# A change to a kernel

A Trainium2 kernel in raw Bass. Each change is traced through the code before it is run; then its result is given, and at the end why.

## The inputs

From the reference program:

~~~python
kernel_name = 'mk_flamingo_gated_d2_seqx_r4_393e32'
~~~

The reference program's inputs, by name, type and shape:

~~~text
x: float32 [2, 512, 256]
ctx_1024: float32 [2, 1024, 256]
mask_BxS2_ff1: float32 [2, 1024]
mask_BxS2_ik0: int32 [2, 1024]
g_xattn: float32 [2]
g_ffn: float32 [2]
L0_xattn_cos: float32 [1024, 32]
L0_xattn_sin: float32 [1024, 32]
L0_xattn_ln_lat_g: float32 [256]
L0_xattn_ln_lat_b: float32 [256]
L0_xattn_ln_ctx_g: float32 [256]
L0_xattn_ln_ctx_b: float32 [256]
L0_xattn_Wq: float32 [256, 1024]
L0_xattn_Wkv: float32 [256, 2048]
L0_xattn_Wo: float32 [1024, 256]
L0_xattn_bo: float32 [256]
L0_ffn_clip_x: float32 [1]
L0_ffn_clip_down: float32 [1]
L0_ffn_w_gate: float32 [704, 256]
L0_ffn_w_up: float32 [704, 256]
L0_ffn_w_down: float32 [256, 704]
L1_xattn_Wq: float32 [256, 256]
L1_xattn_bq: float32 [256]
L1_xattn_Wk: float32 [256, 256]
L1_xattn_bk: float32 [256]
L1_xattn_Wv: float32 [256, 256]
L1_xattn_bv: float32 [256]
L1_xattn_Wo: float32 [256, 256]
L1_xattn_bo: float32 [256]
L1_ffn_kernel: float32 [256, 256]
L1_ffn_bias: float32 [256]
L1_ffn_a: float32 [256, 16]
L1_ffn_b: float32 [16, 256]
~~~

## The kernel

This version passes the check below. Parts that the changes do not touch are left out, as marked.

~~~python
from contextlib import ExitStack
import concourse.bass as bass
from concourse import mybir
F32 = mybir.dt.float32
F32R = mybir.dt.float32r
BF16 = mybir.dt.bfloat16
I32 = mybir.dt.int32
ALU = mybir.AluOpType
ACT = mybir.ActivationFunctionType
AX = mybir.AxisListType
ABSMAX = bass.bass_isa.ReduceOp.absmax
P = 128
D = 256
KC = D // P
NB = 2
S = 512
SK = 1024
QT = S // P
KT = SK // P
NT = NB * QT
# ... lines 21 to 40 left out
def f32(ap):
    return ap.bitcast(F32)
class Steps:
    def __init__(self, engine, semaphore):
        self.engine, self.semaphore, self.count = engine, semaphore, 0
    def step(self, instruction):
        instruction.then_inc(self.semaphore, 1)
        self.count += 1
        return self.count
    def done(self, count=None):
        self.engine.wait_ge(self.semaphore, self.count if count is None else count)
# ... lines 52 to 54 left out
def largest_magnitude(dve, steps, out, least, x):
    steps.step(dve.tensor_reduce(out, x, AX.X, ALU.max))
    steps.link(dve.tensor_reduce(least, x, AX.X, ALU.min))
    steps.link(dve.scalar_tensor_tensor(out=out, in0=least, scalar=-1.0, in1=out, op0=ALU.mult, op1=ALU.max))
def allocate(nc, ctx, tag):
    def sb(name, shape, dt=F32):
        return ctx.enter_context(nc.sbuf_tensor(f"{tag}_{name}", shape, dt))
    def ps(name, shape, dt=F32):
        return ctx.enter_context(nc.psum_tensor(f"{tag}_{name}", shape, dt))
    def sem(name):
        return ctx.enter_context(nc.semaphore(f"{tag}_{name}"))
# ... lines 66 to 80 left out
def prepare(nc, A, K):
    with ExitStack() as ctx:
# ... lines 83 to 116 left out
        s_bias, s_bias_out = sem("bias"), sem("bias_out")
# ... lines 118 to 133 left out
        def _(sp):
            for half in range(2):
                t = slice(half * CT // 2, (half + 1) * CT // 2)
                sp.dma_start(ctx_rows[:, t, :], A["ctx"][half].rearrange("(t p) d -> p t d", p=P)) \
                    .then_inc(s_load["ctx"], 16)
            for b in range(NB):
                sp.dma_start(K["x"][:, b * QT:(b + 1) * QT, :], A["x"][b].rearrange("(t p) d -> p t d", p=P)) \
# ... lines 141 to 144 left out
            sp.wait_ge(s_bias, 1)
            for h in range(4):
                for row, part in enumerate((bias_hi, bias_lo)):
                    sp.dma_start(K["key_bias"][:, row, h, :], f32(part)).then_inc(s_bias_out, 16)
# ... lines 149 to 158 left out
        def _(act):
# ... lines 160 to 179 left out
            for c, (kind, index) in enumerate(chunks):
# ... lines 181 to 191 left out
                else:
                    if kind == "lat" and index == (0, 0):
                        act.wait_ge(s_bias, 1)
# ... lines 195 to 215 left out
        def _(dve):
# ... lines 217 to 242 left out
            dve.tensor_tensor(bias_lo, bias, f32(bias_hi), ALU.subtract).then_inc(s_bias, 1)
# ... lines 244 to 306 left out
def attend_rotary(nc, A, K, W):
    with ExitStack() as ctx:
# ... lines 309 to 313 left out
        keys = [[sb(f"keys{b}{h}", [P, SK], F32R) for h in range(2)] for b in range(2)]
# ... lines 315 to 329 left out
        scores = [ps(f"scores{i}", [P, 2 * S]) for i in range(2)]
# ... lines 331 to 339 left out
        s_scores, s_exp, s_clip = sem("scores"), sem("exp"), sem("clip")
# ... lines 341 to 346 left out
        def each_section(engine, section):
            for b in range(NB):
                section(0, b, True)
            with engine.Fori(1, PAIRS - 1) as pair:
# ... lines 351 to 359 left out
        def _(sp):
# ... lines 361 to 365 left out
            def spread_queries(n, parity):
                sp.wait_ge(s_qs, n + 1)
                for h in range(2):
                    rows = slice(h * DH0, (h + 1) * DH0)
                    for src, dst in ((qs_hi, q_hi), (qs_lo, q_lo)):
                        for half in range(2):
                            sp.dma_start(f32(dst[parity][h][half * DH0:(half + 1) * DH0, :]), f32(src[rows, :])) \
                                .then_inc(s_qdma, 16)
            def spread_keys(n, parity, c):
                pos = slice(c * S, (c + 1) * S)
                sp.wait_ge(s_ks, 2 * n + c + 1)
                for h in range(2):
                    rows = slice(h * DH0, (h + 1) * DH0)
                    for half, src in enumerate((k_hi, k_lo)):
                        sp.dma_start(f32(keys[parity][h][half * DH0:(half + 1) * DH0, pos]), f32(src[rows, pos])) \
# ... lines 381 to 407 left out
        def _(pe):
# ... lines 409 to 430 left out
            def score(n, b, kt):
                u = KT * n + kt
                pe.wait_ge(s_exp, u + 1)
                for h in range(2):
                    k_tile = keys[b][h][:, kt * P:(kt + 1) * P]
                    out = scores[kt % 2][:, h * S:(h + 1) * S]
# ... lines 437 to 482 left out
        def _(act):
# ... lines 484 to 512 left out
            def section(pair, b, more):
                n = 2 * pair + b
                for kt in range(KT):
# ... lines 516 to 522 left out
                    act.activation(probs[kt % 4][:, :], scores[kt % 2][:, :], ACT.Exp, scale=DH0 ** -0.5) \
# ... lines 524 to 554 left out
        def _(dve):
# ... lines 556 to 587 left out
            def invert(n, part):
                dve.wait_ge(s_den, n + 2)
                half = slice(part * S // 2, (part + 1) * S // 2)
                if part == 0:
                    dve.wait_ge(s_norm, n + 1)
                dve.reciprocal(rden[:, half], den[:, half]).then_inc(s_rden, 1)
# ... lines 594 to 644 left out
def load_feed_weights(engine, A, W):
    for i, w in enumerate((A["w_gate"], A["w_up"])):
        engine.dma_start(W["rows"][i][:, 0:FT - 1, :], w[0:(FT - 1) * P, :].rearrange("(t p) d -> p t d", p=P)) \
            .then_inc(W["s_w"][i], 16)
        engine.dma_start(W["rows"][i][0:FLAST, FT - 1, :], w[(FT - 1) * P:FF, :]).then_inc(W["s_w"][i], 16)
# ... lines 650 to 685 left out
        def _(sp):
            sp.dma_start(w[:, :, :], A["wo"].rearrange("(i p) n -> p i n", p=P)).then_inc(s_w, 16)
            for i in range(4):
                at = slice(i * TOK // 4, (i + 1) * TOK // 4)
                sp.dma_start(rows_t[:, :, at], K["attended_t"].rearrange("(i p) t -> p i t", p=P)[:, :, at]) \
                    .then_inc(s_rows[i], 16)
            sp.dma_start(W["rows"][2][:, :, :], A["w_down"].rearrange("(o p) i -> p o i", p=P)) \
                .then_inc(W["s_w"][2], 16)
            sp.dma_start(bo[:, :], A["bo"].partition_broadcast(P)).then_inc(s_bo, 16)
        @block.tensor
        def _(pe):
            pe.wait_ge(s_w, 16)
            for t in range(NT):
                pe.wait_ge(s_rows[t // 2], 16)
                for i in range(INNER // P):
                    mm = pe.matmul(mm_ps[t][:, :], rows_t[:, i, t * P:(t + 1) * P], w[:, i, :],
                                   start=i == 0, stop=i == INNER // P - 1)
                mm.then_inc(s_mm, 1)
        @block.vector
        def _(dve):
            quantise_weights(dve, Steps(dve, s_dve), W)
            dve.wait_ge(s_bo, 16)
            for t in range(NT):
                dve.wait_ge(s_mm, t + 1)
                if t >= 2:
                    dve.wait_ge(s_out, t - 1)
                dve.tensor_tensor(part[:, t % 2, :], mm_ps[t][:, :], bo[:, :], ALU.add).then_inc(s_part, 1)
                dve.wait_ge(s_part, t + 1)
                dve.scalar_tensor_tensor(out=K["x"][:, t, :], in0=part[:, t % 2, :], scalar=K["gates"][:, 0:1],
                                         in1=K["x"][:, t, :], op0=ALU.mult, op1=ALU.add).then_inc(s_out, 1)
MAX_ROWS = 96
SPLIT_PARTS = (("keys_hi", "queries_hi"), ("keys_hi", "queries_lo"), ("keys_lo", "queries_hi"),
               ("keys_lo", "queries_lo"))
MASKED_INITS = 12
MAX_INITS = 2
def masked_tiles(nc, ctx):
    sb, ps, sem = allocate(nc, ctx, "mk")
    M = {"keys": [sb(f"keys{b}", [P, 4, SK], F32R) for b in range(2)],
         "queries": [sb(f"queries{b}", [P, 4, S], F32R) for b in range(2)],
         "max_queries": [sb(f"max_queries{b}", [MAX_ROWS, 4, S], F32R) for b in range(2)],
         "values": [sb(f"values{b}", [P, KT, 4, 2, DH1]) for b in range(2)],
         "s_init": sem("init"), "s_bias": sem("bias"), "s_max_init": sem("max_init"),
         "s_keys": [[sem(f"keys{b}{i}") for i in range(2)] for b in range(2)],
         "s_max_keys": [[sem(f"max_keys{b}{i}") for i in range(2)] for b in range(2)]}
    return M
def masked_constants(pool, M, which):
    parts = []
    for b in range(NB):
        parts += [(M["max_queries"][b][64:MAX_ROWS, :, :], 0.0), (M["keys"][b][64:P, :, :], 0.0),
                  (M["max_queries"][b][64:66, :, :], 1.0), (M["keys"][b][96:98, :, :], 1.0),
                  (M["queries"][b][64:P, :, :], 0.0), (M["queries"][b][64:66, :, :], 1.0)]
    for i in which:
        part, value = parts[i]
        pool.memset(f32(part), value).then_inc(M["s_init"], 1)
        pool.wait_ge(M["s_init"], i + 1)
def head_rows(K, name, quad):
    return K[name].rearrange("(g h d) s -> d g h s", h=4, d=DH1)[:, quad]
def load_keys(engine, K, tile, semaphore, quad, b, i):
    for row, (k, _) in enumerate(SPLIT_PARTS):
        engine.dma_start(f32(tile[row * DH1:(row + 1) * DH1, :, i * S:(i + 1) * S]),
                         head_rows(K, k, quad)[:, :, b * SK + i * S:b * SK + (i + 1) * S]).then_inc(semaphore, 16)
def load_queries(engine, K, tile, semaphore, quad, b):
# ... lines 748 to 759 stand in the diff
        w_int, w_scale = W["int"], W["scale"]
        gate_t = sb("gate_t", [P, KC, FT * P], BF16)
        up_t = sb("up_t", [P, KC, FT * P], BF16)
        down_t = sb("down_t", [P, FT, D], BF16)
        down_scale = sb("down_scale", [P, D])
        diag = sb("diag", [P, KC, P])
        ident_bf = sb("ident_bf", [P, P], BF16)
        x_norm = sb("x_norm", [P, NT, D])
        x_int = sb("x_int", [P, NT, D], BF16)
        x_t = sb("x_t", [P, KC, TOK], BF16)
        silu = sb("silu", [P, 2, S])
        hidden = sb("hidden", [P, FT, TOK])
        h_int = sb("h_int", [P, FT, TOK], BF16)
        magnitude = sb("magnitude", [P, 2, S])
        h_max = sb("h_max", [P, FT * NB])
        stats = sb("stats", [P, NT, 6])
        mv = sb("mv", [P, NT, 2])
        rstd = sb("rstd", [P, NT])
        small = sb("small", [P, 12])
        row_scale = sb("row_scale", [P, 2, FT])
        part = sb("part", [P, 2, D])
        tr = [ps(f"tr{i}", [P, 2 * S], BF16) for i in range(2)]
        gu = [[ps(f"gu{i}{j}", [P, S]) for j in range(2)] for i in range(2)]
        mm_ps = [ps(f"mm{i}", [P, D]) for i in range(2)]
        s_dve, s_var, s_std = sem("dve"), sem("var"), sem("std")
        s_ident, s_xint, s_hint = sem("ident"), sem("xint"), sem("hint")
        s_tr, s_evac, s_diag, s_bcast = sem("tr"), sem("evac"), sem("diag"), sem("bcast")
        s_sig, s_abs, s_hmax = sem("sig"), sem("abs"), sem("hmax")
        s_amax, s_all = sem("amax"), sem("all")
        s_scaled, s_gate, s_up, s_silu, s_hidden = sem("scaled"), sem("gate"), sem("up"), sem("silu"), sem("hidden")
        s_mm, s_part, s_out, s_zero = sem("mm"), sem("part"), sem("out"), sem("zero")
        SIG, XMAX, XSC, XINV, HMAX, HSC, HINV, OSC = range(0, 8)
        w_chunks = [("gate", t) for t in range(0, FT, 2)] + [("up", t) for t in range(0, FT, 2)] \
            + [("down", t) for t in range(0, FT, 2)]
        x_chunks = [("x", (k, b)) for k in range(KC) for b in range(NB)]
        chunks = w_chunks + x_chunks
        def rows_of(t):
            return P if t < FT - 1 else FLAST
# ... lines 798 to 805 stand in the diff
                pool.memset(part, 0.0).then_inc(s_zero, 1)
                pool.wait_ge(s_zero, i + 1)
            for n, dst in enumerate((XMAX, HMAX)):
                masked_constants(pool, M, range(n * MASKED_INITS // 2, (n + 1) * MASKED_INITS // 2))
                pool.wait_ge(s_amax, n + 1)
                pool.partition_all_reduce(small[:, dst:dst + 1], small[:, 8 + n:9 + n], P, ABSMAX).then_inc(s_all, 1)
                pool.wait_ge(s_all, n + 1)
        @block.scalar
        def _(act):
            act.wait_ge(s_var, 1)
            act.activation(rstd[:, :], rstd[:, :], ACT.Sqrt).then_inc(s_std, 1)
            act.activation(small[:, 10:12], K["clips"][:, :], ACT.Sigmoid).then_inc(s_sig, 1)
            for c in range(len(chunks)):
                kind, index = chunks[c]
                act.wait_ge(s_tr, c + 1)
                if kind in ("gate", "up"):
                    dst = (gate_t if kind == "gate" else up_t)[:, :, index * P:(index + 2) * P]
                    src = tr[c % 2][:, 0:4 * P].rearrange("p (k t) -> p k t", k=KC)
                elif kind == "down":
                    dst = down_t[:, index:index + 2, :].rearrange("p t d -> p (t d)")
                    src = tr[c % 2][:, 0:4 * P]
                else:
                    k, b = index
                    dst, src = x_t[:, k, b * S:(b + 1) * S], tr[c % 2][:, 0:S]
                act.activation(dst, src, ACT.Copy).then_inc(s_evac, 1)
            act.wait_ge(s_scaled, 1)
            def magnitude_of(j):
                t, b = j // NB, j % NB
                r = slice(0, rows_of(t))
                act.wait_ge(s_hidden, j + 1)
                if j >= 2:
                    act.wait_ge(s_hmax, j - 1)
                act.activation(magnitude[r, b, :], hidden[r, t, b * S:(b + 1) * S], ACT.Abs).then_inc(s_abs, 1)
            for t in range(FT):
                for b in range(NB):
                    j = NB * t + b
                    r = slice(0, rows_of(t))
                    act.wait_ge(s_gate, j + 1)
                    if j >= 2:
                        act.wait_ge(s_hidden, j - 1)
                    act.activation(silu[r, b, :], gu[b][0][r, :], ACT.Silu, scale=row_scale[r, 0, t:t + 1]) \
                        .then_inc(s_silu, 1)
                    if j >= 1:
                        magnitude_of(j - 1)
            magnitude_of(FT * NB - 1)
        @block.vector
        def _(dve):
            steps = Steps(dve, s_dve)
            def to_integers(x, y, inverse):
                steps.link(dve.tensor_scalar(x, x, inverse, MAGIC, ALU.mult, ALU.add))
                steps.link(dve.tensor_scalar(x, x, MAGIC + 127.0, MAGIC - 128.0, ALU.min, ALU.max))
                steps.link(dve.tensor_scalar(y, x, MAGIC, None, ALU.subtract))
            layer_norm_statistics(dve, None, steps, K["x"], NT, stats, mv, rstd, s_var, s_std)
            dve.tensor_copy(ident_bf[:, :], K["ident"][:, :]).then_inc(s_ident, 1)
            dve.wait_ge(s_zero, 2)
            for o in range(KC):
                dve.tensor_scalar(diag[:, o, :], K["ident"][:, :], w_scale[:, 2, o:o + 1], None, ALU.mult) \
                    .then_inc(s_diag, 1)
            dve.wait_ge(s_std, 1)
            layer_norm_rows(dve, steps, K["x"], x_norm, NT, mv, rstd)
            flat = x_norm[:, :, :].rearrange("p t d -> p (t d)")
            largest_magnitude(dve, steps, small[:, 8:9], small[:, XINV:XINV + 1], flat)
            dve.sem_inc(s_amax, 1)
# ... lines 869 to 880 left out
            def reduce_magnitude(j):
                r = slice(0, rows_of(j // NB))
                dve.wait_ge(s_abs, j + 1)
                dve.tensor_reduce(h_max[r, j:j + 1], magnitude[r, j % NB, :], AX.X, ALU.max).then_inc(s_hmax, 1)
# ... lines 885 to 898 left out
            steps.link(dve.tensor_reduce(small[:, 9:10], h_max[:, :], AX.X, ALU.max))
# ... lines 900 to 917 left out
        def _(pe):
            def turn(c):
# ... lines 920 to 922 left out
                for i in range(4):
# ... lines 924 to 931 left out
                    else:
                        k, b = index
                        src = x_int[:, b * QT + i, k * P:(k + 1) * P]
                        out = tr[c % 2][:, i * P:(i + 1) * P]
                    mm = pe.transpose(out, src, ident_bf[:, :])
                mm.then_inc(s_tr, 1)
            pe.wait_ge(s_ident, 1)
            for c in range(len(w_chunks)):
                turn(c)
            pe.wait_ge(s_diag, 2)
            for o in range(KC):
                mm = pe.matmul(mm_ps[0][:, o * P:(o + 1) * P], K["ones"][:, :], diag[:, o, :], start=True, stop=True)
            mm.then_inc(s_bcast, 1)
            pe.wait_ge(s_xint, 1)
            for c in range(len(w_chunks), len(chunks)):
                turn(c)
            pe.wait_ge(s_evac, len(chunks))
            for t in range(FT):
                for b in range(NB):
                    j = NB * t + b
                    r = slice(0, rows_of(t))
                    if j >= 2:
                        pe.wait_ge(s_silu, j - 1)
                        pe.wait_ge(s_hidden, j - 1)
                    for i, (w, s) in enumerate(((gate_t, s_gate), (up_t, s_up))):
                        for k in range(KC):
                            mm = pe.matmul(gu[b][i][r, :], w[:, k, t * P:t * P + rows_of(t)], x_t[:, k, b * S:(b + 1) * S],
                                           start=k == 0, stop=k == KC - 1)
                        mm.then_inc(s, 1)
            for t in range(NT):
                pe.wait_ge(s_hint, t // QT + 1)
                if t >= 1:
                    pe.wait_ge(s_part, t)
                else:
                    pe.wait_ge(s_part, 1)
                for f in range(FT):
                    n = rows_of(f)
                    mm = pe.matmul(mm_ps[t % 2][:, :], h_int[0:n, f, t * P:(t + 1) * P], down_t[0:n, f, :],
                                   start=f == 0, stop=f == FT - 1)
                mm.then_inc(s_mm, 1)
def query_second(nc, A, K, M):
    with ExitStack() as ctx:
        sb, ps, sem = allocate(nc, ctx, "q2")
        x_norm = sb("x_norm", [P, NT, D])
        x_t = sb("x_t", [P, KC, TOK])
        w_rows = sb("w_rows", [P, KC, D])
        w_t = sb("w_t", [P, KC, D])
        bq = sb("bq", [P, KC])
        stats = sb("stats", [P, NT, 6])
        mv = sb("mv", [P, NT, 2])
        rstd = sb("rstd", [P, NT])
        q = sb("q", [P, 2, S])
        q_hi = sb("q_hi", [P, KC * NB, S], F32R)
        q_lo = sb("q_lo", [P, KC * NB, S], F32R)
        tr = [ps(f"tr{i}", [P, S]) for i in range(4)]
        mm_ps = [ps(f"mm{i}", [P, S]) for i in range(2)]
        s_w, s_dve, s_var, s_std, s_rows = sem("w"), sem("dve"), sem("var"), sem("std"), sem("rows")
        s_tr, s_evac, s_mm, s_q, s_split, s_out = sem("tr"), sem("evac"), sem("mm"), sem("q"), sem("split"), sem("out")
        chunks = [("w", 0)] + [("x", (k, b)) for b in range(NB) for k in range(KC)]
        block = ctx.enter_context(nc.Block())
        @block.gpsimd
        def _(pool):
            for b in range(NB):
                pool.memset(f32(M["max_keys"][b][64:MAX_ROWS, :, :]), 0.0).then_inc(M["s_max_init"], 1)
                pool.wait_ge(M["s_max_init"], b + 1)
        @block.sync
# ... lines 998 to 1005 stand in the diff
                for part, dram in ((q_hi, K["queries_hi"]), (q_lo, K["queries_lo"])):
                    sp.dma_start(dram[o * P:(o + 1) * P, b * S:(b + 1) * S], f32(part[:, j, :])).then_inc(s_out, 16)
            sp.wait_ge(s_out, 32 * KC * NB)
        @block.tensor
        def _(pe):
            for c, (kind, index) in enumerate(chunks):
                if kind == "w":
                    pe.wait_ge(s_w, 32)
                else:
                    pe.wait_ge(s_rows, index[1] + 1)
                if c >= 4:
                    pe.wait_ge(s_evac, c - 3)
                for i in range(4):
                    if kind == "w":
                        src = w_rows[:, i % 2, (i // 2) * P:(i // 2 + 1) * P]
                    else:
                        k, b = index
                        src = x_norm[:, b * QT + i, k * P:(k + 1) * P]
                    mm = pe.transpose(tr[c % 4][:, i * P:(i + 1) * P], src, K["ident"][:, :])
                mm.then_inc(s_tr, 1)
            for j in range(KC * NB):
                b, o = j // KC, j % KC
                pe.wait_ge(s_evac, 1 + KC * (b + 1))
                if j >= 2:
                    pe.wait_ge(s_q, j - 1)
                for k in range(KC):
                    mm = pe.matmul(mm_ps[j % 2][:, :], w_t[:, k, o * P:(o + 1) * P], x_t[:, k, b * S:(b + 1) * S],
                                   start=k == 0, stop=k == KC - 1)
                mm.then_inc(s_mm, 1)
        @block.scalar
        def _(act):
            act.wait_ge(s_var, 1)
            act.activation(rstd[:, :], rstd[:, :], ACT.Sqrt).then_inc(s_std, 1)
            for c, (kind, index) in enumerate(chunks):
                act.wait_ge(s_tr, c + 1)
                if kind == "w":
                    dst = w_t[:, :, :].rearrange("p k o -> p (k o)")
                else:
                    k, b = index
                    dst = x_t[:, k, b * S:(b + 1) * S]
                act.activation(dst, tr[c % 4][:, :], ACT.Copy).then_inc(s_evac, 1)
        @block.vector
        def _(dve):
            steps = Steps(dve, s_dve)
            layer_norm_statistics(dve, None, steps, K["x"], NT, stats, mv, rstd, s_var, s_std)
            dve.wait_ge(s_std, 1)
            layer_norm_rows(dve, steps, K["x"], x_norm, NT, mv, rstd)
            dve.sem_inc(s_rows, NB)
            dve.wait_ge(s_w, 32)
            for j in range(KC * NB):
                o = j % KC
                dve.wait_ge(s_mm, j + 1)
                if j >= 2:
                    dve.wait_ge(s_split, j - 1)
                dve.tensor_scalar(q[:, j % 2, :], mm_ps[j % 2][:, :], bq[:, o:o + 1], DH1 ** -0.5, ALU.add, ALU.mult) \
                    .then_inc(s_q, 1)
                dve.wait_ge(s_q, j + 1)
                steps.link(dve.tensor_copy(q_hi[:, j, :], q[:, j % 2, :]))
                dve.tensor_tensor(q_lo[:, j, :], q[:, j % 2, :], f32(q_hi[:, j, :]), ALU.subtract).then_inc(s_split, 1)
# ... lines 1065 to 1070 stand in the diff
            M[n] for n in ("keys", "queries", "max_queries", "values", "max_keys"))
        probs = [sb(f"probs{i}", [P, 2 * S]) for i in range(4)]
        halves = sb("halves", [P, QT * 4, 2])
        row_max = sb("row_max", [P, QT, 4])
        neg = sb("neg", [P, QT, 2, 4])
        neg_t = sb("neg_t", [8, S])
        out_t = sb("out_t", [P, S])
        rden = sb("rden", [P, QT, 4])
        scores = [ps(f"scores{i}", [P, 2 * S]) for i in range(2)]
        half_ps = [ps(f"half{i}", [P, S]) for i in range(2)]
        acc = ps("acc", [P, S])
        aux = ps("aux", [P, S])
        s_keys, s_max_keys = M["s_keys"], M["s_max_keys"]
        s_max_queries = [sem(f"max_queries{b}") for b in range(2)]
        s_queries = [sem(f"queries{b}") for b in range(2)]
        s_half, s_red, s_max, s_neg_hi, s_neg, s_turn_max, s_neg_t, s_negdma = (
            sem("half"), sem("red"), sem("max"), sem("neg_hi"), sem("neg"), sem("turn_max"), sem("neg_t"),
            sem("negdma"))
        s_scores, s_exp, s_av, s_values = sem("scores"), sem("exp"), sem("av"), sem("values")
        s_out_t, s_turned, s_rden, s_norm = sem("out_t"), sem("turned"), sem("rden"), sem("norm")
        block = ctx.enter_context(nc.Block())
        def each_section(engine, section):
            for b in range(NB):
                section(0, b)
            with engine.Fori(1, QUADS - 1) as quad:
                for b in range(NB):
                    section(quad, b)
            for b in range(NB):
                section(QUADS - 1, b)
        def after(quad, b, ahead):
            return not isinstance(quad, int) or 2 * quad + b + ahead < 2 * QUADS
        def first(quad, b):
# ... lines 1103 to 1109 stand in the diff
        @block.sync
        def _(sp):
            for b in range(NB):
                load_queries(sp, K, max_queries[b], s_max_queries[b], 0, b)
                if b == 0:
                    load_queries(sp, K, queries[0], s_queries[0], 0, 0)
            def section(quad, b):
                n = 2 * quad + b
                sp.wait_ge(s_scores, 16 * n + 1)
                if after(quad, b, 2):
                    load_queries(sp, K, max_queries[b], s_max_queries[b], quad + 1, b)
                    load_keys(sp, K, max_keys[b], s_max_keys[b][0], quad + 1, b, 0)
                if after(quad, b, 1):
                    load_queries(sp, K, queries[1 - b], s_queries[1 - b], quad + b, 1 - b)
                    if not first(quad, b):
                        for i in range(2):
                            load_keys(sp, K, keys[1 - b], s_keys[1 - b][i], quad + b, 1 - b, i)
                if after(quad, b, 2):
                    load_keys(sp, K, max_keys[b], s_max_keys[b][1], quad + 1, b, 1)
            each_section(sp, section)
        @block.tensor
        def _(pe):
            def half_chunk(n, quad, b, j):
                half, h, qt = j // HALF, j // QT % 4, j % QT
                if j == 0:
                    pe.wait_ge(s_max_queries[b], 64 * (quad + 1))
                if j % HALF == 0:
                    pe.wait_ge(s_max_keys[b][half], 64 * (quad + 1))
                pe.wait_ge(s_red, HALVES * n + j + 1)
                pe.matmul(half_ps[j % 2][:, :], max_queries[b][:, h, qt * P:(qt + 1) * P],
                          max_keys[b][:, h, half * S:(half + 1) * S], start=True, stop=True).then_inc(s_half, 1)
            def turn_max(n):
                pe.wait_ge(s_neg, n + 1)
                if not isinstance(n, int) or n > 0:
                    pe.wait_ge(s_norm, n)
                for qt in range(QT):
                    mm = pe.transpose(aux[0:8, qt * P:(qt + 1) * P],
                                      neg[:, qt, :, :].rearrange("p a h -> p (a h)"), K["ident"][:, :])
                mm.then_inc(s_turn_max, 1)
            def score(n, b, kt, hh):
                pe.wait_ge(s_exp, 16 * n + 2 * kt + hh + 1)
                for h in range(2):
                    mm = pe.matmul(scores[hh][:, h * S:(h + 1) * S],
                                   keys[b][:, 2 * hh + h, kt * P:(kt + 1) * P], queries[b][:, 2 * hh + h, :],
                                   start=True, stop=True)
                mm.then_inc(s_scores, 1)
            def attend(n, b, kt):
                pe.wait_ge(s_exp, 16 * n + 2 * kt + 2 + 2)
                if kt == 0:
                    pe.wait_ge(s_values, n + 1)
                    pe.wait_ge(s_out_t, n + 1)
                for h in range(4):
                    mm = pe.matmul(acc[32 * h:32 * h + 32, :],
                                   values[b][:, kt, h, :, :].rearrange("p a d -> p (a d)"),
                                   probs[(2 * kt + h // 2) % 4][:, (h % 2) * S:(h % 2 + 1) * S],
                                   start=kt == 0, stop=kt == KT - 1)
                mm.then_inc(s_av, 1)
            def turn_output(n, last=False):
                pe.wait_ge(s_out_t, n + 2)
                pe.wait_ge(s_norm, n + 1)
                if not last:
                    pe.wait_ge(s_neg_t, n + 2)
                for qt in range(QT):
                    mm = pe.transpose(aux[:, qt * P:(qt + 1) * P], out_t[:, qt * P:(qt + 1) * P], K["ident"][:, :])
# ... lines 1174 to 1185 stand in the diff
                pe.wait_ge(s_negdma, 16 * n + 16)
                for kt in range(KT):
                    maxima = maxima_at(quad, b, kt)
                    def some(count):
                        for _ in range(min(count, len(maxima))):
                            ahead, j = maxima.pop(0)
                            half_chunk(n + ahead, quad + (b + ahead) // 2, (b + ahead) % 2, j)
                    if kt % 4 == 0:
                        pe.wait_ge(s_keys[b][kt // 4], 64 * (quad + 1))
                    share = len(maxima) // 4
                    score(n, b, kt, 0)
                    some(share)
                    score(n, b, kt, 1)
                    some(share)
                    if kt > 0:
# ... lines 1201 to 1207 stand in the diff
                        turn_max(n + 1)
            each_section(pe, section)
            attend(2 * QUADS - 1, 1, KT - 1)
            turn_output(2 * QUADS - 1, last=True)
        @block.scalar
        def _(act):
            act.sem_inc(s_exp, 2)
            act.sem_inc(s_out_t, 1)
            def place_max(n, b):
                act.wait_ge(s_turn_max, n + 1)
                act.activation(neg_t[:, :], aux[0:8, :], ACT.Copy).then_inc(s_neg_t, 1)
                act.wait_ge(s_neg_t, n + 1)
                act.dma_start(f32(queries[b][MAX_ROWS:MAX_ROWS + 2, :, :]), neg_t[:, :]).then_inc(s_negdma, 16)
            def output_out(n):
                act.wait_ge(s_av, 8 * n + 8 + 2)
                act.wait_ge(s_turned, n + 1)
                act.activation(out_t[:, :], acc[:, :], ACT.Copy).then_inc(s_out_t, 1)
            place_max(0, 0)
            def section(quad, b):
                n = 2 * quad + b
                for kt in range(KT):
                    for hh in range(2):
                        act.wait_ge(s_scores, 16 * n + 2 * kt + hh + 1)
                        act.wait_ge(s_av, 8 * n + kt + 1)
                        act.activation(probs[(2 * kt + hh) % 4][:, :], scores[hh][:, :], ACT.Exp).then_inc(s_exp, 1)
                    if kt == 0 and not first(quad, b):
                        output_out(n - 1)
                    if kt == 4 and after(quad, b, 1):
                        act.wait_ge(s_negdma, 16 * n + 16)
                        place_max(n + 1, 1 - b)
            each_section(act, section)
            output_out(2 * QUADS - 1)
        @block.gpsimd
        def _(pool):
            pool.sem_inc(s_av, 2)
            for b in range(NB):
                pool.memset(values[b][:, :, :, 1, :], 1.0).then_inc(M["s_init"], 1)
                pool.wait_ge(M["s_init"], MASKED_INITS + 1 + b)
            def stage_values(quad, b, last_av):
                pool.wait_ge(s_av, last_av)
                pool.tensor_copy(values[b][:, :, :, 0, :],
                                 K["v1"].rearrange("p t (g h d) -> p g t h d", h=4, d=DH1)[:, quad, b * KT:(b + 1) * KT]) \
                    .then_inc(s_values, 1)
            stage_values(0, 0, 2)
            def section(quad, b):
                if after(quad, b, 1):
                    stage_values(quad + b, 1 - b, 8 * (2 * quad + b) + 2)
            each_section(pool, section)
        @block.vector
        def _(dve):
            dve.sem_inc(s_red, 2)
            dve.sem_inc(s_norm, 1)
            def reduce_half(n, j):
                half, h, qt = j // HALF, j // QT % 4, j % QT
                dve.wait_ge(s_half, HALVES * n + j + 1)
                dve.tensor_reduce(halves[:, qt * 4 + h, half:half + 1], half_ps[j % 2][:, :], AX.X, ALU.max) \
                    .then_inc(s_red, 1)
            def negate_max(n, first_one=False):
                dve.wait_ge(s_red, HALVES * n + HALVES + 2)
                if not first_one:
                    dve.wait_ge(s_turn_max, n)
                dve.tensor_reduce(row_max[:, :, :].rearrange("p t h -> p (t h)"), halves[:, :, :], AX.X, ALU.max) \
                    .then_inc(s_max, 1)
                dve.wait_ge(s_max, n + 1)
                dve.tensor_scalar(neg[:, :, 0, :].bitcast(F32R), row_max[:, :, :], -1.0, None, ALU.mult) \
                    .then_inc(s_neg_hi, 1)
                dve.wait_ge(s_neg_hi, n + 1)
                dve.scalar_tensor_tensor(out=neg[:, :, 1, :].bitcast(F32R), in0=row_max[:, :, :], scalar=-1.0,
                                         in1=neg[:, :, 0, :], op0=ALU.mult, op1=ALU.subtract).then_inc(s_neg, 1)
            def normalise(n, quad, b):
                dve.wait_ge(s_turned, n + 2)
                turned = aux[:, :].rearrange("p (t h c) -> p t h c", t=QT, h=4)
                dve.wait_ge(s_norm, n + 1)
                dve.reciprocal(rden[:, :, :], turned[:, :, :, DH1]).then_inc(s_rden, 1)
                dve.wait_ge(s_rden, n + 1)
                for qt in range(QT):
                    last = dve.tensor_tensor(
# ... lines 1285 to 1293 stand in the diff
                    for ahead, j in maxima_at(quad, b, kt):
                        reduce_half(n + ahead, j)
                    if kt == 2 and not first(quad, b):
                        normalise(n - 1, quad - 1 + b, 1 - b)
                    if kt == 3 and after(quad, b, 1):
                        negate_max(n + 1)
            each_section(dve, section)
            normalise(2 * QUADS - 1, QUADS - 1, 1)
def finish(nc, A, K):
    with ExitStack() as ctx:
        sb, ps, sem = allocate(nc, ctx, "fin")
        w_rows = sb("w_rows", [P, KC, D])
        w_t = sb("w_t", [P, KC, D])
        rows_t = sb("rows_t", [P, KC, TOK])
        bo = sb("bo", [P, D])
        kern = sb("kern", [P, KC, D])
        lora_a = sb("lora_a", [P, KC, RANK])
        lora_b = sb("lora_b", [RANK, D])
        lora_t = sb("lora_t", [RANK, TOK])
        ff_bias = sb("ff_bias", [P, D])
        part = sb("part", [P, 2, D])
        x_norm = sb("x_norm", [P, NT, D])
        x_t = sb("x_t", [P, KC, TOK])
        y = sb("y", [P, NT, D])
        stats = sb("stats", [P, NT, 6])
        mv = sb("mv", [P, NT, 2])
        rstd = sb("rstd", [P, NT])
        small = sb("small", [P, 4])
        tr = [ps(f"tr{i}", [P, S]) for i in range(4)]
        mm_ps = [ps(f"mm{i}", [P, D]) for i in range(2)]
        low = [ps(f"low{i}", [RANK, S]) for i in range(2)]
        s_w, s_kern, s_load, s_dve, s_var, s_std, s_rows = (
            sem("w"), sem("kern"), sem("load"), sem("dve"), sem("var"), sem("std"), sem("rows"))
        s_tr, s_evac, s_mm, s_part, s_out = sem("tr"), sem("evac"), sem("mm"), sem("part"), sem("out")
        s_low, s_low_t, s_amax, s_all, s_wint, s_store = (
            sem("low"), sem("low_t"), sem("amax"), sem("all"), sem("wint"), sem("store"))
        chunks = [("w", (0, 0))] + [("attn", (k, b)) for b in range(NB) for k in range(KC)] \
            + [("x", (k, b)) for b in range(NB) for k in range(KC)]
        block = ctx.enter_context(nc.Block())
        @block.sync
        def _(sp):
            sp.dma_start(w_rows[:, :, :], A["wo1"].rearrange("(o p) i -> p o i", p=P)).then_inc(s_w, 16)
            sp.dma_start(kern[:, :, :], A["kern"].rearrange("(k p) n -> p k n", p=P)).then_inc(s_kern, 16)
            sp.dma_start(bo[:, :], A["bo1"].partition_broadcast(P)).then_inc(s_load, 16)
            sp.dma_start(ff_bias[:, :], A["ff_bias"].partition_broadcast(P)).then_inc(s_load, 16)
            sp.dma_start(lora_a[:, :, :], A["lora_a"].rearrange("(k p) n -> p k n", p=P)).then_inc(s_load, 16)
            sp.dma_start(lora_b[:, :], A["lora_b"]).then_inc(s_load, 16)
            for t in range(NT):
                sp.wait_ge(s_out, NT + t + 1)
                sp.dma_start(A["out"][t // QT, (t % QT) * P:(t % QT + 1) * P, :], y[:, t, :]).then_inc(s_store, 16)
            sp.wait_ge(s_store, 16 * NT)
        @block.gpsimd
        def _(pool):
            pool.wait_ge(s_amax, 1)
            pool.partition_all_reduce(small[:, 1:2], small[:, 0:1], P, ABSMAX).then_inc(s_all, 1)
        @block.tensor
        def _(pe):
            def turn(c):
                kind, (k, b) = chunks[c]
                if c >= 4:
                    pe.wait_ge(s_evac, c - 3)
                for i in range(4):
                    if kind == "w":
                        src = w_rows[:, i % 2, (i // 2) * P:(i // 2 + 1) * P]
                    else:
                        src = (K["attn_rows"] if kind == "attn" else x_norm)[:, b * QT + i, k * P:(k + 1) * P]
# ... lines 1360 to 1364 left out
            for t in range(NT):
                pe.wait_ge(s_evac, 1 + KC * (t // QT + 1))
# ... lines 1367 to 1383 left out
            for t in range(NT):
                pe.wait_ge(s_low_t, t // QT + 1)
# ... lines 1386 to 1443 left out
def gated_cross_attention(nc, A):
    with ExitStack() as ctx:
        K = {}
# ... lines 1447 to 1449 left out
        for name, shape in (("keys_hi", [D, CTOK]), ("keys_lo", [D, CTOK]), ("queries_hi", [D, TOK]),
                            ("queries_lo", [D, TOK]), ("attended_t", [INNER, TOK]), ("key_bias", [NB, 2, 4, SK])):
# ... lines 1452 to 1463 left out
        with ExitStack() as second:
            M = masked_tiles(nc, second)
            feed_quantised(nc, A, K, M, W)
            M["max_keys"] = [second.enter_context(nc.sbuf_tensor(f"mk_max_keys{b}", [MAX_ROWS, 4, SK], F32R))
                             for b in range(2)]
            query_second(nc, A, K, M)
            attend_masked(nc, A, K, M)
# ... lines 1471 to 1495 left out
~~~

## The check

Each version is built for the chip and then run in the instruction-level simulator with its race detector on. The run must end, and the outputs must be finite and agree with the reference within bounds. A version can fail by a data race, a semaphore race, a deadlock, NaN or inf, wrong values, a read of memory that it has not written, or a refusal by the build. The simulator fills memory that was never written with NaN and refuses most reads of bytes that still belong to an earlier tile. The race detector takes semaphore waits and drains, with what follows from them, as order. Queue order serves between TensorE's matmuls and transposes, except in the row-tile case below; on another engine it does not order a compute instruction's write after an earlier compute instruction's read, whatever the distance. It also counts as data races, when nothing orders them, two engines on one PSUM bank and 32-partition quadrant, reads included; two matmuls from different row tiles of one tiling mode into one bank and quadrant; and two Pool instructions in which different Q7 cores both read or both write the same 16 partitions, the cores being counted from each operand's start partition. A wait on an engine's compute instruction covers its earlier compute instructions. Most reads of SBUF or PSUM bytes last written under another tensor's name are refused, padding included.

## Change 1, to the kernel above

~~~diff
--- before.py
+++ after.py
@@ -748,12 +748,13 @@
     for row, (_, q) in enumerate(SPLIT_PARTS):
         engine.dma_start(f32(tile[row * DH1:(row + 1) * DH1, :, :]),
                          head_rows(K, q, quad)[:, :, b * S:(b + 1) * S]).then_inc(semaphore, 16)
-def first_keys(engine, K, M, name):
+def first_keys(engine, K, M, name, constants, count):
     for b in range(NB):
-        tile = M[name][b]
         for i in range(2):
-            load_keys(engine, K, tile, M[f"s_{name}"][b][i], 0, b, i)
-        engine.dma_start(f32(tile[64:66, :, :]), K["key_bias"][b]).then_inc(M["s_bias"], 16)
+            load_keys(engine, K, M[name][b], M[f"s_{name}"][b][i], 0, b, i)
+    engine.wait_ge(constants, count)
+    for b in range(NB):
+        engine.dma_start(f32(M[name][b][64:66, :, :]), K["key_bias"][b]).then_inc(M["s_bias"], 16)
 def feed_quantised(nc, A, K, M, W):
     with ExitStack() as ctx:
         sb, ps, sem = allocate(nc, ctx, "ffq")
@@ -798,8 +799,7 @@
         block = ctx.enter_context(nc.Block())
         @block.sync
         def _(sp):
-            sp.wait_ge(M["s_init"], MASKED_INITS)
-            first_keys(sp, K, M, "keys")
+            first_keys(sp, K, M, "keys", M["s_init"], MASKED_INITS)
         @block.gpsimd
         def _(pool):
             for i, part in enumerate((hidden[FLAST:P, FT - 1, :], h_max[:, :])):
@@ -998,8 +998,7 @@
         def _(sp):
             sp.dma_start(w_rows[:, :, :], A["wq1"].rearrange("(o p) i -> p o i", p=P)).then_inc(s_w, 16)
             sp.dma_start(bq[:, :], A["bq1"].rearrange("(k p) -> p k", p=P), allow_slow_non_contiguous=True).then_inc(s_w, 16)
-            sp.wait_ge(M["s_max_init"], MAX_INITS)
-            first_keys(sp, K, M, "max_keys")
+            first_keys(sp, K, M, "max_keys", M["s_max_init"], MAX_INITS)
             for j in range(KC * NB):
                 b, o = j // KC, j % KC
                 sp.wait_ge(s_split, j + 1)
@@ -1065,6 +1064,7 @@
 def attend_masked(nc, A, K, M):
     HALVES = 2 * QT * 4
     HALF = HALVES // 2
+    AHEAD = 8
     with ExitStack() as ctx:
         sb, ps, sem = allocate(nc, ctx, "msk")
         keys, queries, max_queries, values, max_keys = (
@@ -1103,7 +1103,7 @@
             return isinstance(quad, int) and quad == 0 and b == 0
         def maxima_at(quad, b, kt):
             if first(quad, b) and kt < 4:
-                return [(1, j) for j in range(8 * kt, 8 * kt + 8)]
+                return [(1, j) for j in range(AHEAD + 6 * kt, AHEAD + 6 * kt + 6)]
             if kt < 4:
                 return [(1, j) for j in range(HALF + 4 * kt, HALF + 4 * kt + 4)] if after(quad, b, 1) else []
             return [(2, j) for j in range(4 * kt - 16, 4 * kt - 12)] if after(quad, b, 2) else []
@@ -1174,12 +1174,21 @@
                 mm.then_inc(s_turned, 1)
             pe.sem_inc(s_turned, 1)
             pe.wait_ge(M["s_bias"], 64)
-            for j in range(HALVES):
-                half_chunk(0, 0, 0, j)
-            turn_max(0)
-            for b in range(NB):
-                for i in range(2):
-                    pe.wait_ge(s_keys[b][i], 64)
+            pe.wait_ge(s_max_queries[0], 64)
+            for half in range(2):
+                pe.wait_ge(s_max_keys[0][half], 64)
+            for i in range(HALF):
+                h, qt = i // QT, i % QT
+                if i >= 2:
+                    pe.wait_ge(s_red, 2 * i)
+                for half in range(2):
+                    mm = pe.matmul(scores[i % 2][:, half * S:(half + 1) * S], max_queries[0][:, h, qt * P:(qt + 1) * P],
+                                   max_keys[0][:, h, half * S:(half + 1) * S], start=True, stop=True)
+                mm.then_inc(s_half, 2)
+            for j in range(AHEAD):
+                half_chunk(1, 0, 1, j)
+                if j == 1:
+                    turn_max(0)
             def section(quad, b):
                 n = 2 * quad + b
                 pe.wait_ge(s_queries[b], 64 * (quad + 1))
@@ -1201,7 +1210,7 @@
                         attend(n, b, kt - 1)
                     elif not first(quad, b):
                         attend(n - 1, 1 - b, KT - 1)
-                    some(2 * share)
+                    some(len(maxima))
                     if kt == 1 and not first(quad, b):
                         turn_output(n - 1)
                     if kt == 4 and after(quad, b, 1):
@@ -1285,9 +1294,14 @@
                         K["attn_rows"][:, b * QT + qt, :].rearrange("p (g h d) -> p g h d", h=4, d=DH1)[:, quad],
                         turned[:, qt, :, 0:DH1], rden[:, qt, :].unsqueeze(2).to_broadcast([P, 4, DH1]), ALU.mult)
                 last.then_inc(s_norm, 1)
-            for j in range(HALVES):
-                reduce_half(0, j)
+            for i in range(HALF):
+                h, qt = i // QT, i % QT
+                dve.wait_ge(s_half, 2 * i + 2)
+                dve.tensor_reduce(halves[:, qt * 4 + h, :], scores[i % 2][:, :].rearrange("p (i s) -> p i s", i=2),
+                                  AX.X, ALU.max).then_inc(s_red, 2)
             negate_max(0, first_one=True)
+            for j in range(AHEAD):
+                reduce_half(1, j)
             def section(quad, b):
                 n = 2 * quad + b
                 for kt in range(KT):
~~~

### Trace

1. Hunks in order.
 - `first_keys`: key loads (rows 0-63) now come before a wait on `constants`; the bias DMAs into rows 64-65 follow. Touches `s_keys`, `s_max_keys`, `s_bias`.
 - `feed_quantised` and `query_second`: the wait moves into `first_keys`, as `s_init` 12 and `s_max_init` 2.
 - `AHEAD = 8`; `maxima_at` for the first section gives six indices per kt, from 8.
 - PE prologue: head 0's maxima go into `scores`, with `s_half` rising by 2; eight chunks of n=1 go into `half_ps`; `turn_max(0)` moves inside them; four `s_keys` waits go.
 - `some(2 * share)` becomes `some(len(maxima))`.
 - DVE prologue: 16 two-bank reductions, `s_red` by 2, then `reduce_half(1, 0..7)`.

2. Early key loads. Do they cross the Pool memsets? `head_rows` gives h=4, d=DH1 over `D` = 256. `SPLIT_PARTS` has four entries, and the bias starts at row 64, so DH1 = 16 and the loads write rows 0-63. Pool writes `[64:P]`, `[96:98]` of `keys` and `[64:MAX_ROWS]` of `max_keys`. The partitions are disjoint. The bias does hit memset rows 64-65. It follows `engine.wait_ge(constants, count)`: `range(0,6)` and `range(6,12)` bring `s_init` to 12, each memset incrementing, and the two `max_keys` memsets bring `s_max_init` to 2. Closed.

3. Sources and semaphore totals. The moved loads read `keys_hi` and `keys_lo` in DRAM, whose writers are in left-out lines. The old wait was on memsets of this same block, so no printed line makes it an order with those writers. `s_bias` gets two DMAs per call, 4 x 16 = 64 in all, and PE waits for 64, the full total. Each `s_keys[b][i]` gets 4 x 16 = 64, again the full total. SP depends on Pool, Pool on `s_amax`, and DVE needs nothing of `first_keys`, so no cycle arises.

4. PE prologue operands. `scores[i % 2]` is 1024 fp32, two 2 KiB banks; each matmul writes 512 columns, one bank. The operands are those of `half_chunk`: 96 rows of `max_queries[0]` and `max_keys[0]`. Their arrival is covered by `pe.wait_ge(s_max_queries[0], 64)` and both `s_max_keys[0][half]` waits, and rows 64-65 by `s_bias` 64.

5. Reuse of `scores` by hand. DVE starts `s_red` at 2 and adds 2 per reduction.
 - i=0,1: first writes in this block, no wait.
 - i=2: waits 4, which reduction 0 makes; it read `scores[0]`.
 - i=9: waits 18 = 2 + 2*8, so reduction 7 is done, the last reader of `scores[1]`.
 - i=15: waits 30 = 2 + 2*14, so reduction 13 is done.
 DVE waits `s_half` 2i+2: 2 at i=0, 20 at i=9, 32 at i=15. The increment sits on the second matmul; TensorE matmuls complete in program order, so it covers the first half too. While DVE reads one pair of banks, PE writes the other pair. No collision.

6. Is an increment of 2 on a compute instruction legal? The Trainium skill, in its overview's key constraints, says compute semaphores increment by 1, which would speak against `mm.then_inc(s_half, 2)` and `.then_inc(s_red, 2)`. The kernel already uses `dve.sem_inc(s_red, 2)`, but that is a different kind of instruction and proves little. The same `then_inc` call takes an amount argument, 16 on DMAs, and the printed lines show no limit on compute. This stays as a residual risk of a refusal. In counting, a step of 2 lands consistently with every threshold above.

7. Reduction shape. The input `[P, 2, 512]` reduces over X to `[P, 2]`; the output `halves[:, qt * 4 + h, :]` is `[P, 2]`. Here h = i // 4 and qt = i % 4, the layout of `reduce_half`. One input from PSUM, output in SBUF fp32: legal on VectorE. The 16 values of i cover all 16 rows of `halves`.

8. Joint between prologue and n=1. `half_chunk(1, 0, 1, 0)` waits `s_max_queries[1]` 64, `s_max_keys[1][0]` 64 and `s_red` 33. The even steps make that 34, all 16 reductions done. j=1 waits 34, also met. PE then runs `turn_max(0)`, waiting `s_neg` 1. `negate_max(0)` waits `s_red` 34 and needs nothing of n=1, so it gets there. j=2 waits 35, from `reduce_half(1, 0)`, which waits `s_half` 33, given at j=0 before `turn_max(0)`. j=7 waits 40, given by reduction 5. No cycle.

9. Does `reduce_half(1, 0)` overwrite `halves` while `negate_max(0)` reads it? DVE queue order would not suffice for the write after a read. The reading `tensor_reduce` increments `s_max`, and `dve.wait_ge(s_max, n + 1)` follows before any later reduction. Closed. `neg` for n=1 is rewritten only after `s_turn_max` 1.

10. Later maxima of n=1. kt=0..3 give 8-13, 14-19, 20-25, 26-31: with 0-7, all 32 once. PE and DVE both read `maxima_at`, so the orders agree. share = 6 // 4 = 1, so `some` takes 1, 1 and then the remaining 4 through `some(len(maxima))`; the old `2 * share` would have left two. With a list of four the split stays 1, 1, 2. j=8 waits `s_red` 41 = 34 + 7. j=16 waits `s_max_keys[1][1]` 64 through `j % HALF == 0`. `negate_max(1)` waits 66 = 2 + 32 + 32. For n=2, j=0 waits 65, met after reduction 30 of n=1.

11. `scores` passing to the section. `score(0, 0, 0, 0)` waits `s_exp` 1, met by the initial 2, which says nothing about DVE's prologue reads. Does PE overwrite under a reduction, or share a bank with it? PE already passed `s_red` 33 at the first n=1 chunk, so every prologue read is complete. ACT reads `scores` only after `s_scores`, so after that too. Closed.

12. Removed `s_keys` waits. Section (0,0) waits `s_keys[0][0]` at kt=0 and `[0][1]` at kt=4 for 64; section (0,1) does it for `keys[1]`. SP reloads `keys[0]` only after `s_scores` 17, the first score of n=1, after both waits; `keys[1]` only after 33. Increments of two quads therefore cannot mix before a wait of 64.

13. Reloads of the max tiles. SP in section (0,0) waits `s_scores` 1, issued by PE after every prologue read of `max_keys[0]` and `max_queries[0]`. In (0,1) it waits 17, after all 32 chunks of n=1. `place_max(0, 0)` still follows `s_turn_max` 1, and `aux` has no other user then.

14. Weighing. No race, cycle, unwritten read or changed value follows. The riskiest access is PE's first `score` write over `scores` after DVE's prologue reads, closed by `pe.wait_ge(s_red, HALVES * n + j + 1)` at n=1, j=0, which needs 33. What remains is the increment of 2 on compute instructions. The forecast is that this version passes.

Verdict before the run: it passes the check (chance of passing: 88 in 100).

### Result

The version passed the check.

## Why change 1 passed

A near version deadlocked:

~~~text
DeadlockException: Deadlock detected!
simulate(): machine quiescent with 26 timeline(s) still parked — deadlock:
  core 0 I-3703: parked on SemWait { wait: SyncWait { sync_type: semaphore, id: 225, ant_name: Some("msk_scores"), wait_mode: sem_ge_imm, wait_value: Some(17), wait_reg: None }, receive_overhead_ns: 0 }
  core 0 I-3949: parked on SemWait { wait: SyncWait { sync_type: semaphore, id: 218, ant_name: Some("msk_red"), wait_mode: sem_ge_imm, wait_value: Some(47), wait_reg: None }, receive_overhead_ns: 29 }
[cut]
~~~

From that version to this one:

~~~diff
--- before.py
+++ after.py
@@ -1211,5 +1211,5 @@
                     elif not first(quad, b):
                         attend(n - 1, 1 - b, KT - 1)
-                    some(2 * share)
+                    some(len(maxima))
                     if kt == 1 and not first(quad, b):
                         turn_output(n - 1)
~~~

The place most easily broken is the first section's list of maxima. `maxima_at` now returns six per `kt`, so `share = len(maxima) // 4` is 1. DVE reduces all six. PE issues 1, then 1, then whatever the last call takes. With `some(len(maxima))` that is four, so both engines walk 8 to 31 alike.

The near version used `some(2 * share)`, which takes two. PE issues 8 to 11 at `kt` 0 and drops 12 and 13. At `kt` 1 it asks for j = 14, and `pe.wait_ge(s_red, HALVES * n + j + 1)` is 32 + 14 + 1 = 47, the parked `msk_red` wait. `s_red` starts at 2, gains 32 in the prologue, 8 for the chunks ahead and 4 for 8 to 11: 46. DVE's next reduction, j = 12, needs `s_half` 45, but it stands at 32 + 8 + 4 = 44. SP's wait for `msk_scores` 17 is a consequence, since PE never reaches n = 1.

The deciding rule, from the code: each index that DVE reduces must be issued by PE in the same order. The early key loads and the reuse of `scores` also hold, through disjoint partitions and the `s_red` waits.

The trace in hindsight. Step 10 decided it: it split six as 1, 1 and 4 and noted that `2 * share` "would have left two", exactly what the near version left. Its counts for `s_red` recount correctly, as do those in steps 5, 8 and 12. Step 1 is false in one phrase: it calls the prologue's work "head 0's maxima", but the loop over `HALF` with `h, qt = i // QT, i % QT` covers all four heads of n = 0, as step 7 has it. The forecast does not rest on that phrase. Step 6 left open the increment of 2 on compute instructions. The build and simulator accept it. The Trainium skill's overview gives 1 for compute semaphores, so the two disagree, and the pass settles nothing about the chip, where it is not run. Step 3 rested on left-out writers of `keys_hi` and `keys_lo`; the pass shows no race reported there.

To carry over. When a change alters the length of a work list that one engine consumes in rounded shares and another consumes whole, add up the shares for each length and compare the first skipped index with both engines' semaphore thresholds.
